# A change to a kernel

A Trainium2 kernel in Tile. Each change is traced through the code before it is run; then its result is given, and at the end why.

## The inputs

From the reference program:

~~~python
kernel_name = 'mk_flamingo_gated_d2_seqx_r4_f7d096'
~~~

The reference program's inputs, by name, type and shape:

~~~text
x: float32 [1, 2048, 256]
ctx_2048: float32 [1, 1601, 512]
mask_BxS2_if0: int32 [1, 1601]
mask_BxS2_ik0: int32 [1, 1601]
g_xattn: float32 [2]
g_ffn: float32 [2]
L0_xattn_W_in: float32 [256, 256]
L0_xattn_b_in: float32 [256]
L0_xattn_g_res: float32 [256]
L0_xattn_g_init: float32 [512]
L0_ffn_router_w: float32 [256, 8]
L0_ffn_router_b: float32 [8]
L0_ffn_w1: float32 [8, 256, 2048]
L0_ffn_w2: float32 [8, 1024, 256]
L1_xattn_b: float32 [1]
L1_ffn_rw1: float32 [256, 1024]
L1_ffn_rb1: float32 [1024]
L1_ffn_rw2: float32 [1024, 8]
L1_ffn_rb2: float32 [8]
L1_ffn_w1: float32 [8, 256, 1024]
L1_ffn_b1: float32 [8, 1024]
L1_ffn_w2: float32 [8, 1024, 256]
L1_ffn_b2: float32 [8, 256]
~~~

## The kernel

This version passes the check below. Parts that the changes do not touch are left out, as marked.

~~~python
import math
from contextlib import ExitStack
import numpy as np
import concourse.bass as bass
import concourse.tile as tile
from concourse import mybir
from concourse.bass import ds
F32 = mybir.dt.float32
F16 = mybir.dt.float16
I32 = mybir.dt.int32
AF = mybir.ActivationFunctionType
ALU = mybir.AluOpType
# ... lines 13 to 16 left out
P = 128
N = 2048
D = 256
NA = N // P
NP = NA // 2
# ... lines 22 to 25 left out
HC = H0 // P
T0 = NA + E - 1
T1 = 2 * NA + E - 1
# ... lines 29 to 32 left out
BL = [(0, 2), (2, 4), (6, 4), (10, 4), (14, 2)]
# ... lines 34 to 39 left out
NW = 14
# ... lines 41 to 47 left out
        self.at = {}
    def add(self, name, w):
        self.at[name] = (self.n, w)
        self.n += w
C32 = Cols()
for _n, _w in (("id", P), ("ti", P), ("on", P), ("L", P), ("seg", 2 * KC), ("s5", 5 * E), ("s9", 9 * E),
               ("pad", 1), ("e8", E), ("thr", NA), ("k", 40), ("dum", 1), ("sel", 4)):
    C32.add(_n, _w)
C16 = Cols()
for _n, _w in (("id", P), ("ti", P), ("ts", P), ("on", P), ("io", P), ("tok", NA), ("tkm", 2 * NA)):
    C16.add(_n, _w)
def constants():
# ... lines 60 to 75 left out
    put(a, C32, "thr", P * np.arange(NA)[None, :])
# ... lines 77 to 84 left out
    put(h, C16, "tok", k + P * np.arange(NA)[None, :])
    put(h, C16, "tkm", k + P * np.array([a0 + i for a0, na in BL for _ in range(2) for i in range(na)])[None, :] - N)
    return {"cst32": a, "cst16": h}
def body(tc, A, out, upto=4):
    nc = tc.nc
    V, S, G, T = nc.vector, nc.scalar, nc.gpsimd, nc.tensor
    with ExitStack() as root:
# ... lines 92 to 114 left out
        lg = const([P, NA, E], F32, "lg")
# ... lines 116 to 122 left out
        X = {}
        def xa(a):
            return X["t"][a // 2][:, a % 2, :]
# ... lines 126 to 149 left out
        def stats(pool, a, dst):
            s6 = pool.tile([P, 6], F32, name="s6", tag="s6", bufs=3)
            V.bn_stats(s6, xa(a))
            V.bn_aggr(dst[:, a, :], s6)
# ... lines 154 to 160 left out
        def split(dst, src, lo):
            if lo == "G":
                S.activation(src, src, AF.Copy, scale=WS)
                S.activation(dst[0], src, AF.Copy)
                G.tensor_sub(dst[1], src, dst[0])
# ... lines 166 to 168 left out
        def first_max(pool, lgv, tag, m, oh):
            n = lgv.shape[1]
            V.tensor_reduce(m, lgv, AX.X, ALU.max)
            q = pool.tile([P, 8, E], F32, name=f"{tag}q", tag=f"{tag}q")[:, 0:n]
            V.tensor_tensor(q, lgv, m[:, :, None].to_broadcast([P, n, E]), ALU.is_ge)
            V.tensor_tensor(q, q, k32("e8")[:, None, :].to_broadcast([P, n, E]), ALU.mult)
            w = pool.tile([P, 8], F32, name=f"{tag}w", tag=f"{tag}w")[:, 0:n]
            V.tensor_reduce(w, q, AX.X, ALU.max)
            V.tensor_tensor(oh.rearrange("p e a -> p a e"), q, w[:, :, None].to_broadcast([P, n, E]), ALU.is_equal)
        class Slots:
            def __init__(self, pool, tmp, psum, sizes, NT, tag):
                self.tmp, self.psum, self.sizes, self.NT, self.tag = tmp, psum, sizes, NT, tag
                self.n = sum(sizes)
                self.first = [sum(sizes[:g]) for g in range(len(sizes))]
                w = self.n + len(sizes)
                buf = pool.tile([P, E * w], F16, name=f"{tag}buf")
                self.buf = [buf[:, E * (c + g):E * (c + g + n + 1)] for g, (c, n) in enumerate(zip(self.first, sizes))]
# ... lines 186 to 195 left out
            def group(self, g):
                n, c0 = self.sizes[g], self.first[g]
# ... lines 198 to 211 left out
                V.tensor_reduce(rk, z.rearrange("p e a -> p a e"), AX.X, ALU.add)
# ... lines 213 to 217 left out
                for c in range(0, n, 4):
                    w = min(4, n - c)
                    V.tensor_tensor(self.ohr[:, c0 + c:c0 + c + w], k16("io")[:, None, :].to_broadcast([P, w, P]), self.tr[:, 1, s + 1 + c:s + 1 + c + w, None].to_broadcast([P, w, P]), ALU.is_equal)
# ... lines 221 to 225 left out
            def tiles(self, scr):
# ... lines 227 to 230 left out
                cmp = self.carve(E, NA)
                V.tensor_tensor(cmp, pt[:, :, None].to_broadcast([P, E, NA]), k32("thr")[:, None, :].to_broadcast([P, E, NA]), ALU.is_gt)
                te = self.carve(E)
                V.tensor_reduce(te, cmp, AX.X, ALU.add)
                self.si = self.carve(E)
                V.tensor_tensor_scan(self.si, k32("on")[:, 0:E], te, 0.0, ALU.mult, ALU.add)
# ... lines 237 to 239 left out
                for g, n in enumerate(self.sizes):
                    s = self.first[g] + g
                    z = self.carve(E, n + 1)
                    V.tensor_tensor(z, self.buf[g].rearrange("p (e a) -> p e a", e=E), se[:, :, None].to_broadcast([P, E, n + 1]), ALU.mult)
                    V.tensor_reduce(self.tf[:, s:s + n + 1], z.rearrange("p e a -> p a e"), AX.X, ALU.add)
                V.tensor_add(self.tf, self.tf, self.tr[:, 0])
            def oht(self, dst, g):
                n, s = self.sizes[g], self.first[g] + g + 1
                V.tensor_tensor(dst, k16("io")[:, None, 0:self.NT].to_broadcast([P, n, self.NT]), self.tf[:, s:s + n, None].to_broadcast([P, n, self.NT]), ALU.is_equal)
            def experts(self, keep):
                NT = self.NT
                ce = self.carve(NT, E)
                V.tensor_tensor(ce, k32("k")[:, 0:NT, None].to_broadcast([P, NT, E]), self.si[:, None, :].to_broadcast([P, NT, E]), ALU.is_ge)
                cf = self.carve(NT)
                V.tensor_reduce(cf, ce, AX.X, ALU.add)
                ek = keep.tile([P, NT], I32, name=f"{self.tag}ek")
                V.tensor_scalar(ek, cf, float(E - 1), None, ALU.min)
                return ek
            def places(self, keep):
                out_ = keep.tile([P, self.n], I32, name=f"{self.tag}posc")
                pf = self.carve(self.n)
                for g, n in enumerate(self.sizes):
                    s, c = self.first[g] + g + 1, self.first[g]
# ... lines 263 to 269 left out
        def slot_weights(slots, keep, pwf, oht, o3, scale, tag):
# ... lines 271 to 275 left out
            for c0, m in o3:
                for z in range(2):
                    G.tensor_tensor(m[:, :, z, :], oht(c0, m.shape[1]), p16[:, z, c0:c0 + m.shape[1], None].to_broadcast([P, m.shape[1], NT]), ALU.mult)
# ... lines 279 to 282 left out
            ws = keep.tile([P, NT], F32, name=f"{tag}ws")
# ... lines 284 to 289 left out
                return self.pool.tile([P, 512], F32, name=name, tag="stg", bufs=self.bufs)
# ... lines 291 to 313 left out
        def stage1(keep, wA):
            with ExitStack() as st:
                sp = Staging(st.enter_context(tc.tile_pool(name="w0s1", bufs=1)), 12)
                w1p = st.enter_context(tc.tile_pool(name="s1", bufs=1))
                w2p = st.enter_context(tc.tile_pool(name="s1b", bufs=2))
                w3p = st.enter_context(tc.tile_pool(name="s1c", bufs=3))
                ps2 = st.enter_context(tc.tile_pool(name="s1p", bufs=2, space=PSUM))
                ps1 = st.enter_context(tc.tile_pool(name="s1q", bufs=1, space=PSUM))
                cx = w1p.tile([P, NW, 2 * D], F32, name="cx")
# ... lines 323 to 331 left out
                def load(shape, src, name):
                    t = w1p.tile(shape, F32, name=name)
                    nc.sync.dma_start(t, src)
                    return t
                wu = w1p.tile([P, 512], F16, name="wu")
# ... lines 337 to 339 left out
                G.memset(mrow, 0)
# ... lines 341 to 345 left out
                bin_ = load([P, D], A["L0_xattn_b_in"].partition_broadcast(P), "bin_")
                def load_x(j0, j1):
                    for j in range(j0, j1):
                        nc.sync.dma_start(X["t"][j], rows2(A["x"][0], j))
# ... lines 350 to 353 left out
                G.memset(cx[96:P, NW - 1, :], 0.0)
# ... lines 355 to 360 left out
                load_x(2, NP)
# ... lines 362 to 365 left out
                gb = w1p.tile([P, D], F32, name="gb")
                G.tensor_scalar(gb, gin, tg[:, 0:1], BCO, ALU.mult, ALU.mult)
                G.tensor_scalar(bin_, bin_, tg[:, 0:1], None, ALU.mult)
                def weave(*threads):
                    threads = [list(t) for t in threads]
                    while any(threads):
                        for t in threads:
                            if t:
                                t.pop(0)()
                def run_all(*threads):
                    for t in threads:
                        for f in t:
                            f()
                def inv_sqrt(v, s1, s2, n, tag, out_, scale=None):
                    w, s, r, q = (w2p.tile([P, n], F32, name=f"{tag}{c}", tag=f"{tag}{c}") for c in "wsrq")
                    def first():
                        V.tensor_scalar(w, v(), s1, s2, ALU.mult, ALU.add)
                        S.activation(s, w, AF.Sqrt)
                    todo = [first, lambda: V.reciprocal(r, s), lambda: V.tensor_mul(q, w, r), lambda: V.tensor_mul(q, q, r),
                            lambda: V.tensor_scalar(q, q, -0.5, 1.5, ALU.mult, ALU.add)]
                    if scale is None:
                        return todo + [lambda: V.tensor_mul(out_, r, q)]
                    return todo + [lambda: V.scalar_tensor_tensor(out_, r, scale, q, ALU.mult, ALU.mult)]
# ... lines 389 to 396 stand in the diff
                def ctx_gain(g, h):
                    cv = cx[:, GR[g][0] + 2 * h:GR[g][0] + 2 * h + 2, 0:D]
                    G.tensor_tensor(cv, cv, gb[:, None, :].to_broadcast([P, 2, D]), ALU.mult)
                def ctx_norm(g):
                    g0, g1 = GR[g][0], GR[g][1] if g < 2 else NW
                    m = g1 - g0
                    ri = w2p.tile([P, m], F32, name="ri", tag=f"ri{m}")
                    def fill(f):
                        n = GR[f][1] - GR[f][0]
                        Ls[f] = w2p.tile([P, 4, P], F32, name="Ls", tag="Ls")
                        dts[f] = w2p.tile([P, 4, D], F32, name="dt", tag="dt", bufs=3)
                        V.tensor_tensor(Ls[f][:, 0:n], k32("L")[:, None, :].to_broadcast([P, n, P]), ri[:, GR[f][0] - g0:GR[f][1] - g0, None].to_broadcast([P, n, P]), ALU.mult)
                    return inv_sqrt(lambda: ss[:, g0:g1], 1.0 / (2 * D), EPS, m, f"c{m}", ri) + [lambda f=f: fill(f) for f in range(g, g + 1 if g < 2 else 4)]
                pds = {}
                def ctx_mm(g, h):
                    pd = pds[g, h] = ps2.tile([P, 2, D], F32, name="pd", tag="pd")
                    for i in range(2):
                        T.matmul(pd[:, i, :], Ls[g][:, 2 * h + i, :], cx[:, GR[g][0] + 2 * h + i, 0:D], start=True, stop=True)
                def ctx_out(g, h):
                    g0, g1 = GR[g]
                    dt_ = dts[g]
                    done = S.activation(dt_[:, 2 * h:2 * h + 2, :], pds.pop((g, h)), AF.Copy)
                    if 2 * h + 2 < g1 - g0:
                        return done
                    i0, i1 = g0, g1
# ... lines 422 to 424 left out
                    if g1 == NW:
# ... lines 426 to 429 left out
                wt = w1p.tile([P, 2, D], F32, name="wt")
                wg = w1p.tile([P, 2, D], F32, name="wg")
                ws_ = w1p.tile([P, 2], F32, name="ws_")
# ... lines 433 to 438 left out
                proj = [lambda: V.tensor_tensor(wg, wn, gr[:, None, :].to_broadcast([P, 2, D]), ALU.mult),
                        lambda: V.tensor_reduce(ws_, wg, AX.X, ALU.add),
# ... lines 441 to 444 left out
                plug = w1p.tile([P, NA], I32, name="plug")
                def plugs():
                    def tile_(shape, dt, name):
                        return w1p.tile(shape, dt, name=name)
# ... lines 449 to 452 left out
                    bf, ohh, ohl = tile_([P, 2, KC], F16, "bf"), tile_([P, KC, NA], F16, "ohh"), tile_([P, KC, P], F16, "ohl")
                    bd, bs, be, pl = tile_([P, NA], F16, "bd"), tile_([P, NA], F32, "bs"), tile_([P, NA], F16, "be"), tile_([P, NA], F32, "pl")
# ... lines 455 to 465 left out
                    def rows(c):
                        w = min(4, KC - c)
                        V.tensor_tensor(ohl[:, c:c + w], k16("io")[:, None, :].to_broadcast([P, w, P]), bf[:, 1, c:c + w, None].to_broadcast([P, w, P]), ALU.is_equal)
                    def place():
                        p = M["t"] = misc("pct")
                        for c in range(KC):
                            T.matmul(p[:, 0:NA], ohl[:, c, :], ohh[:, c, :], start=(c == 0), stop=(c == KC - 1))
                    def cumulate():
                        V.tensor_sub(be, bs, bd)
                        p = M["u"] = misc("pcu")
                        T.matmul(p[:, 0:NA], k16("ti"), bd, start=True, stop=False)
                        T.matmul(p[:, 0:NA], k16("on"), be, start=False, stop=True)
                    return [turn,
# ... lines 479 to 493 left out
                            lambda: V.tensor_tensor(ohh, k16("io")[:, None, 0:NA].to_broadcast([P, KC, NA]), bf[:, 0, :, None].to_broadcast([P, KC, NA]), ALU.is_equal),
                            lambda: rows(0), lambda: rows(4), lambda: rows(8), lambda: rows(12), place,
                            lambda: V.tensor_scalar(bd, M["t"][:, 0:NA], 1.0, None, ALU.min),
                            lambda: V.tensor_tensor_scan(bs, k32("on")[:, 0:NA], bd, 0.0, ALU.mult, ALU.add),
                            cumulate,
                            lambda: V.tensor_scalar(pl, M["u"][:, 0:NA], -1.0, 0.0, ALU.add, ALU.max),
                            lambda: V.tensor_scalar(plug, pl, float(NK - 1), None, ALU.min)]
                rwc = w1p.tile([P, 2, 32], F32, name="rwc")
                def router_weights():
                    prs = ps1.tile([P, 512], F32, name="prs", tag="misc")
                    for k in range(2):
                        T.matmul(prs[:, 0:E], k32("on"), rw[:, k, :], start=(k == 0), stop=(k == 1))
                    rws = w1p.tile([P, E], F32, name="rws")
                    V.memset(rwc, 0.0)
                    V.tensor_scalar(rws, prs[:, 0:E], 1.0 / D, None, ALU.mult)
                    V.tensor_tensor(rwc[:, :, 0:E], rw, rws[:, None, :].to_broadcast([P, 2, E]), ALU.subtract)
                mv = w1p.tile([P, NA, 2], F32, name="mv")
                mv2 = w1p.tile([P, NA, 2], F32, name="mv2")
                rg = w1p.tile([P, NA], F32, name="rg")
                def transposed(j, tag):
                    pt = ps2.tile([P, 2, 2, P], F32, name="pt", tag="pt")
                    for a in range(2):
                        for k in range(2):
                            T.transpose(pt[:, a, k, :], X["t"][j][:, a, P * k:P * k + P], ident)
                    xt = w2p.tile([P, 2, 2, P], F32, name=tag, tag="xt", bufs=4)
                    S.activation(xt, pt, AF.Copy)
# ... lines 520 to 526 stand in the diff
                    xts[j] = transposed(j, "xt1")
                def x_mm(j):
                    ph = phs[j] = ps2.tile([P, 2, D], F32, name="ph", tag="ph")
                    for b in range(2):
                        for k in range(2):
                            T.matmul(ph[:, b, :], xts[j][:, b, k, :], wt[:, k, :], start=(k == 0), stop=(k == 1))
                def x_add(j):
                    for b in range(2):
                        a = 2 * j + b
                        done = V.scalar_tensor_tensor(xa(a), phs[j][:, b, :], rg[:, a:a + 1], xa(a), ALU.mult, ALU.add)
                    return done
                slots = Slots(w1p, w2p, lambda name: ps1.tile([P, 512], F32, name=name, tag="misc"), G0, CAP0, "r0")
                m0 = w1p.tile([P, NA], F32, name="m0")
                r2 = w1p.tile([P, NA], F32, name="r2")
                plts = {}
                def gather(a):
                    G.indirect_dma_start(out=xa(a), out_offset=None, in_=dep[:, :], in_offset=bass.IndirectOffsetOnAxis(ap=plug[:, a:a + 1], axis=0), compute_op=ALU.add)
                def l_turn(j):
                    xts[j] = transposed(j, "xt2")
                def l_stats(a):
                    stats(w3p, a, mv2)
                def l_mm(g):
                    n, j0 = G0[g], slots.first[g] // 2
# ... lines 550 to 558 left out
                def l_gain(g):
                    a0, a1 = slots.first[g], slots.first[g] + G0[g]
                    return inv_sqrt(lambda: mv2[:, a0:a1, 1], 1.0, EPS, a1 - a0, f"l2{g}", r2[:, a0:a1])
                def l_pick(g):
                    a0, n = slots.first[g], G0[g]
                    lv = lg[:, a0:a0 + n, :]
                    V.tensor_tensor(lv.rearrange("p (q b) e -> p b q e", b=2), plts[g].rearrange("p b (q e) -> p b q e", e=32)[:, :, :, 0:E], r2[:, a0:a0 + n].rearrange("p (q b) -> p b q", b=2)[:, :, :, None].to_broadcast([P, 2, n // 2, E]), ALU.mult)
                    V.tensor_tensor(lv, lv, rb[:, None, :].to_broadcast([P, n, E]), ALU.add)
                    pick0(slots, g, m0)
                def l_out(g):
                    a0, n = slots.first[g], G0[g]
                    nb = w2p.tile([P, 8], F32, name="nb", tag="nb")[:, 0:n]
                    V.scalar_tensor_tensor(nb, mv2[:, a0:a0 + n, 0], -1.0, r2[:, a0:a0 + n], ALU.mult, ALU.mult)
                    for j in range(a0 // 2, (a0 + n) // 2):
                        xn = w2p.tile([P, 2, D], F32, name="xn2", tag="xn", bufs=3)
                        for b in range(2):
                            a = 2 * j + b
                            S.activation(xn[:, b, :], xa(a), AF.Identity, scale=r2[:, a:a + 1], bias=nb[:, a - a0:a - a0 + 1])
                        stored.append(nc.sync.dma_start(rows2(xn_d, j), xn))
# ... lines 578 to 585 left out
                        ctx_mm(g, h)
                        ctx_out(g, h)
                def squares(i0, i1):
                    for i in range(i0, i1):
                        ctx_square(i)
                def wl(n):
                    for _ in range(n):
                        if wloads:
                            wloads.pop(0)()
                def sp_(n=1):
                    for _ in range(n):
                        if splits:
                            splits.pop(0)()
                            wl(1)
                plug_ = plugs()
                pwu = ps1.tile([P, 512], F32, name="pwu", tag="plt")
                EN = mybir.EngineType
                with tc.manual_schedule(engines={EN.DVE, EN.Activation, EN.PE, EN.Pool, EN.SP}):
# ... lines 604 to 612 stand in the diff
                    dummies(DUM[1])
                    run_all(plug_[5:9])
                    squares(0, 2)
                    ctx_gain(0, 0)
                    run_all(xg_[1:])
                    squares(2, 4)
                    ctx_gain(0, 1)
                    run_all(proj[0:5])
                    c0 = ctx_norm(0)
                    c0[0]()
                    dummies(DUM[2])
                    proj[5]()
                    weave(c0[1:], plug_[9:13])
                    squares(4, 6)
                    ctx_gain(1, 0)
                    squares(6, 8)
                    ctx_gain(1, 1)
                    x_mm(0)
                    ctx_mm(0, 0)
                    ctx_mm(0, 1)
                    run_all(plug_[13:16])
                    c1 = ctx_norm(1)
                    c1[0]()
                    run_all(plug_[16:18])
                    run_all(c1[1:])
                    squares(8, 10)
                    ctx_gain(2, 0)
                    squares(10, 12)
                    ctx_gain(2, 1)
                    ctx_out(0, 0)
                    ctx_out(0, 1)
                    squares(12, 14)
                    ctx_gain(3, 0)
# ... lines 646 to 715 stand in the diff
            return Q0, stored, rt
        def finish():
            for j in range(NP):
# ... lines 719 to 724 stand in the diff
            first_max(slots.tmp, lg[:, a], "a0", m[:, a], slots.one_hot(g))
            slots.group(g)
        def route0(slots, pool, keep, m, gen):
            n, NT = NA, slots.NT
            slots.tiles(pool.tile([P, 1024], F32, name="scr0"))
            oht = pool.tile([P, n, NT], F16, name="oht0")
            o2 = pool.tile([P, n, NT], F16, name="o20")
            px = slots.psum("px")
            for g, c0 in enumerate(slots.first):
                cs = slice(c0, c0 + G0[g])
                slots.oht(oht[:, cs], g)
                V.tensor_tensor(o2[:, cs], oht[:, cs], k16("tok")[:, cs, None].to_broadcast([P, G0[g], NT]), ALU.mult)
                for c in range(c0, c0 + G0[g]):
                    T.matmul(px[:, 0:NT], slots.ohr[:, c, :], o2[:, c, :], start=(c == 0), stop=(c == n - 1))
            idx = keep.tile([P, NT], I32, name="idx")
            routed = V.tensor_copy(idx, px[:, 0:NT])
            with tc.issue_after(routed.ins):
                ek = slots.experts(keep)
            if not gen:
                overflow(slots.si, NT)
            dl = pool.tile([P, n, E], F32, name="dl")
            sc = pool.tile([P, n], F32, name="sc0")
            with tc.issue_after(routed.ins):
                V.tensor_tensor(dl, lg, m[:, :, None].to_broadcast([P, n, E]), ALU.subtract)
                S.activation(dl, dl, AF.Exp)
                V.tensor_reduce(sc, dl, AX.X, ALU.add)
                V.reciprocal(sc, sc)
                V.tensor_scalar(sc, sc, tg[:, 2:3], PS, ALU.mult, ALU.mult)
            o3 = pool.tile([P, n, 2, NT], F16, name="o30")
            wsl = slot_weights(slots, keep, sc, lambda c, k: oht[:, c:c + k], [(0, o3)], 1.0 / (PS * WS), "w0")
            return idx, ek, wsl, slots.places(keep), routed
        def moe0(l0, rt, wA, wB, sp, W0, NT, tag, extra, stored):
            mp = l0.enter_context(tc.tile_pool(name="m0" + tag, bufs=1))
            m2 = l0.enter_context(tc.tile_pool(name="m0b" + tag, bufs=2))
            U = {}
            idx, ek, wsl, posc, routed = rt
# ... lines 761 to 763 left out
            def quarter(q):
                wq.append(Quarter(q, wA, wB, sp))
                todo.extend(lambda e=e: wq[q].unit(e, "VG"[e % 2]) for e in range(E))
            todo, kt = [], []
            wq = [W0] if W0 else []
            if not W0:
                quarter(0)
                while todo:
                    todo.pop(0)()
            def fetch(k):
                evs[k] = nc.values_load(ek[0:1, k:k + 1], engines=[PE], min_val=0, max_val=E - 1)
                xg = m2.tile([P, D], F32, name="xg", tag="xg", bufs=3)
                G.indirect_dma_start(out=xg, out_offset=None, in_=xn_d[:, :], in_offset=bass.IndirectOffsetOnAxis(ap=idx[:, k:k + 1], axis=0))
# ... lines 777 to 782 left out
                xs.append(t)
                ya.append(mp.tile([P, D], F32, name=f"ya{k}"))
# ... lines 785 to 817 left out
            for i in range(len(items) + 2):
                if i < len(items):
# ... lines 820 to 824 left out
                    if k == 2 and q == NQ - 1:
                        U["u1"] = [load_u1(wA, sp, 0, "w1t", todo, True), None]
                        U["u2"] = [[load_u2(wA, sp, 0, 0, "w2t", todo), None], [None, None]]
                        todo[:] = [f for pair in zip(todo[:E], todo[E:]) for f in pair]
                    for _ in range(1 if q < NQ - 1 and k % 2 else 2 if q == NQ - 1 else 0):
                        if todo and k > 2:
                            with tc.issue_after(routed.ins):
                                todo.pop(0)()
                    if (q, k) == (1, 3) and not tag:
                        with tc.issue_after(stored.ins):
                            for j in range(NP):
                                nc.sync.dma_start(rows2(x1_d, j), X["t"][j])
# ... lines 837 to 845 left out
            assert not todo
            for a in range(NA):
                G.indirect_dma_start(out=xa(a), out_offset=None, in_=y_d[0:NT * P, :], in_offset=bass.IndirectOffsetOnAxis(ap=posc[:, a:a + 1], axis=0), compute_op=ALU.add)
            return U
        def load_u1(pool, sp, hh, tag, todo, mix=False):
# ... lines 851 to 856 left out
            todo += [lambda e=e: unit(e) for e in range(E)]
            return t
        def load_u2(pool, sp, hh, r, tag, todo, lo="V"):
# ... lines 860 to 864 left out
            todo += [lambda e=e: unit(e) for e in range(E)]
            return t
        def keys_prep(xp):
            KT = xp.tile([P, NH, KT_ * P], F16, name="KT")
            Vt = xp.tile([P, KT_, D], F32, name="Vt")
            def emit(pa, m2, sp):
# ... lines 871 to 885 left out
                def one_hot():
                    koh = [sp("koh").bitcast(F16).rearrange("p (c t) -> p c t", t=P) for _ in range(2)]
                    for c in range(0, KC, 4):
                        w = min(4, KC - c)
                        V.tensor_tensor(koh[c // 8][:, c % 8:c % 8 + w], k16("io")[:, None, :].to_broadcast([P, w, P]), H["kf"][:, 1, c:c + w, None].to_broadcast([P, w, P]), ALU.is_equal)
                    ksl = t1([P, KC, 2, KT_], F16, "ksl")
                    for z in range(2):
                        V.tensor_tensor(ksl[:, :, z, :], k16("io")[:, None, 0:KT_].to_broadcast([P, KC, KT_]), H["kf"][:, 0, :, None].to_broadcast([P, KC, KT_]), ALU.is_equal)
                    V.tensor_tensor(ksl[:, :, 0, :], ksl[:, :, 0, :], k16("tok")[:, 0:KC, None].to_broadcast([P, KC, KT_]), ALU.mult)
# ... lines 895 to 915 left out
                def fill(k):
                    kg = sp("kg")
                    G.indirect_dma_start(out=kg, out_offset=None, in_=A["ctx_2048"][0], in_offset=bass.IndirectOffsetOnAxis(ap=H["kidx"][:, k:k + 1], axis=0))
                    kc = sp("kc").bitcast(F16).rearrange("p (h c d) -> p h c d", c=4, d=HD)
                    kv = kg[:, 0:D].rearrange("p (h d) -> p h d", d=HD)
                    G.tensor_copy(kc[:, :, 0, :], kv)
                    G.tensor_sub(kc[:, :, 1, :], kv, kc[:, :, 0, :])
                    G.tensor_copy(kc[:, :, 2, :], kc[:, :, 0, :])
                    G.memset(kc[:, :, 3, :], 0.0)
                    G.memset(kc[:, :, 3, 0:2], 1.0)
                    G.tensor_copy(kc[:, :, 3, 2:4], H["b16"][:, None, :, k].to_broadcast([P, NH, 2]))
                    G.tensor_copy(Vt[:, k, :], kg[:, D:])
# ... lines 928 to 933 left out
                todo = [slots, one_hot, index]
                for k in range(KT_):
                    todo += [lambda k=k: fill(k), lambda k=k: turn(k, 0), lambda k=k: turn(k, 4)]
                return todo
            return KT, Vt, emit
        def attend_packed(ctx, KT, Vt, R, idle):
            kp = ctx.enter_context(tc.tile_pool(name="a1", bufs=1))
# ... lines 941 to 946 left out
            for i in range(4):
# ... lines 948 to 950 left out
                m32s.append(t)
            mv3 = kp.tile([P, NA, 2], F32, name="mv3")
            QTs = {}
            def queries(qb):
                todo = []
                a0, na = BL[qb]
# ... lines 957 to 959 left out
                def head():
                    for a in range(a0, a0 + na):
                        stats(k2, a, mv3)
                    r = rsqrt_v(k2, mv3[:, a0:a0 + na, 1], EPS, na, "l3")
                    V.tensor_scalar(r, r, HD ** -0.5, None, ALU.mult)
                    nb = k2.tile([P, na], F32, name="nb3", tag="nb3")
                    V.scalar_tensor_tensor(nb, mv3[:, a0:a0 + na, 0], -1.0, r, ALU.mult, ALU.mult)
                    hold["r"], hold["nb"] = r, nb
                def prep(i):
                    a = a0 + i
                    lo = V if qb < 2 else G
                    q32 = k2.tile([P, NH, HD], F32, name="q32", tag="q32")
                    r, nb = hold["r"][:, i:i + 1], hold["nb"][:, i:i + 1]
                    lo.tensor_scalar(q32.rearrange("p h d -> p (h d)"), xa(a), r, nb, ALU.mult, ALU.add)
                    qc = k2.tile([P, NH, 3, HD], F16, name="qc", tag="qc")
                    S.activation(qc[:, :, 0:2, :], xa(a).rearrange("p (h d) -> p h d", d=HD)[:, :, None, :].to_broadcast([P, NH, 2, HD]), AF.Identity, scale=r, bias=nb)
# ... lines 976 to 982 left out
                def maxima(i, h):
                    sa = pA.tile([P, 512], F32, name="sa", tag="A")
                    T.matmul(sa, QT[0:96, h, P * i:P * i + P], KT[0:96, h, :], start=True, stop=True)
                    V.tensor_reduce(hold[i][:, h:h + 1], sa, AX.X, ALU.max, negate=True)
# ... lines 987 to 993 left out
                todo.append(head)
                for i in range(na):
                    todo.append(lambda i=i: prep(i))
                for g in range(2):
                    for i in range(na):
                        for h in range(4 * g, 4 * g + 4):
                            todo.append(lambda i=i, h=h: maxima(i, h))
                        todo.append(lambda i=i, g=g: turn(i, g))
                return todo
# ... lines 1003 to 1008 left out
            def score(qb, g, k):
                QT, n = QTs[qb], P * BL[qb][1]
                for t in range(2):
# ... lines 1012 to 1017 left out
                    if k == 1:
                        ps = k2.tile([P, 2, QB], F32, name="ps", tag="ps")[:, :, 0:n]
                        G.tensor_add(ps, pes[qb, g, 0, t], pe)
                        sums[qb, g, t] = ps
                    elif k > 1:
                        ps = sums[qb, g, t]
                        G.tensor_add(ps, ps, pe)
            def weigh(qb, g, k):
# ... lines 1026 to 1032 left out
                if k == KT_ - 1:
                    ot = k2.tile([P, QB], F32, name="ot", tag="ot")[:, 0:n]
                    S.activation(ot, pos_.pop((qb, g)), AF.Copy)
                    late.append((qb, g, ot))
            def wind_up(qb, g, ot):
                a0, na = BL[qb]
# ... lines 1039 to 1041 left out
                    T.matmul(pl[HD * j:HD * (j + 1), :], k32("on")[:, 0:HD], sums[qb, g, j // 2][:, j % 2, :], start=True, stop=True, tile_position=(0, HD * j))
# ... lines 1043 to 1053 left out
                on = k2.tile([P, 4, 4, HD], F32, name="on", tag="on", bufs=1)[:, 0:na]
                V.tensor_tensor(on, qo.rearrange("p i (j d) -> p i j d", d=HD), rl.rearrange("p (i j) -> p i j", j=4)[:, :, :, None].to_broadcast([P, na, 4, HD]), ALU.mult)
                for i in range(na // 2):
                    xv = X["t"][a0 // 2 + i][:, :, P * g:P * g + P]
# ... lines 1058 to 1079 left out
        def attend_any(ctx):
            gp = ctx.enter_context(tc.tile_pool(name="g1", bufs=1))
            g2 = ctx.enter_context(tc.tile_pool(name="g2", bufs=2))
# ... lines 1083 to 1094 left out
            for c in range(KC):
                n = min(P, NK - P * c)
                kg = g2.tile([P, 2 * D], F32, name="kgg", tag="kgg")
# ... lines 1098 to 1105 left out
            mvg = gp.tile([P, NA, 2], F32, name="mvg")
            for a in range(NA):
                stats(g2, a, mvg)
            r = rsqrt_v(gp, mvg[:, :, 1], EPS, NA, "lg")
            V.tensor_scalar(r, r, HD ** -0.5, None, ALU.mult)
            for a in range(NA):
                q32 = g2.tile([P, D], F32, name="qg", tag="qg")
                V.tensor_scalar(q32, xa(a), mvg[:, a, 0:1], r[:, a:a + 1], ALU.subtract, ALU.mult)
# ... lines 1114 to 1116 left out
                qT = g2.tile([P, 2, P], F32, name="qT", tag="qT")
                V.tensor_copy(qT, pt)
                og = g2.tile([P, D], F32, name="og", tag="og")
                for h in range(NH):
# ... lines 1121 to 1125 left out
                    L = g2.tile([P, NKP], F32, name="Lg", tag="Lg")
                    V.scalar_tensor_tensor(L, sc_.rearrange("p a b -> p (a b)")[:, 0:NKP], kany, am, ALU.mult, ALU.add)
                    nm = g2.tile([P, 1], F32, name="nm", tag="nm")
                    V.tensor_reduce(nm, L, AX.X, ALU.max, negate=True)
                    ls = g2.tile([P, 1], F32, name="ls", tag="ls")
                    S.activation(L, L, AF.Exp, bias=nm, accum_out=ls)
                    V.reciprocal(ls, ls)
                    PT_ = g2.tile([P, KC, P], F32, name="PTg", tag="PTg", bufs=1)
# ... lines 1134 to 1143 left out
                V.scalar_tensor_tensor(xa(a), og, tg[:, 1:2], xa(a), ALU.mult, ALU.add)
        class Router:
            def __init__(self, ctx, keep, NT, tag):
                rp = ctx.enter_context(tc.tile_pool(name="b1" + tag, bufs=1))
# ... lines 1148 to 1150 left out
                self.lg1 = rp.tile([P, NA, E], F32, name="lg1")
                self.g1 = rp.tile([P, 2, 2, H0], F16, name="g1")
                self.g2 = rp.tile([P, HC, 32], F32, name="g2")
# ... lines 1154 to 1156 left out
                self.mv4 = rp.tile([P, NA, 2], F32, name="mv4")
                self.NT, self.tag = NT, tag
                self.slots = Slots(rp, self.r2, lambda name: self.pT.tile([P, 512], F32, name=name, tag="T"), [2 * na for _, na in BL], NT, "r1" + tag)
                self.pw = rp.tile([P, 2 * NA], F32, name="pw")
            def setup(self):
                r2 = self.r2
                g1, g2, br = self.g1, self.g2, self.br
                def first():
                    G.memset(g2, 0.0)
                    G.memset(self.ones, 1.0)
                    nc.sync.dma_start(g2[:, :, 0:E], A["L1_ffn_rw2"].rearrange("(c p) e -> p c e", p=P))
                    V.tensor_scalar(g2, g2, 0.5 / WS, None, ALU.mult)
                    nc.sync.dma_start(self.rb2, A["L1_ffn_rb2"].partition_broadcast(P))
                    b32 = self.scratch("b32")[0:33]
                    G.memset(b32, 0.0)
                    for r in (0, 32):
                        nc.sync.dma_start(b32[r:r + 1, :], A["L1_ffn_rb1"][None, :])
                    V.tensor_scalar(br, b32, WS, None, ALU.mult)
                    V.scalar_tensor_tensor(br[32:33], b32[32:33], WS, br[32:33], ALU.mult, ALU.subtract)
                    zr = self.scratch("zr")[:, 0:D]
                    G.memset(zr, 0.0)
                    nc.sync.dma_start(xm_d[N:N + P, :], zr)
                    nc.sync.dma_start(acc[N:N + P, :], zr)
                def part(k):
                    s = self.scratch("g1s")
                    nc.sync.dma_start(s, A["L1_ffn_rw1"][P * k:P * (k + 1), :])
                    for c in range(0, H0, 512):
                        split([g1[:, w, k, c:c + 512] for w in range(2)], s[:, c:c + 512], "G")
                return [first, lambda: part(0), lambda: part(1)]
            def block(self, qb):
                r2, pT, pA, mv4 = self.r2, self.pT, self.pA, self.mv4
                a0, na = BL[qb]
                n = P * na
                asl = slice(a0, a0 + na)
                H = {}
                def head():
                    for a in range(a0, a0 + na):
                        stats(r2, a, mv4)
# ... lines 1195 to 1198 left out
                    for jj in range(na // 2):
                        nc.sync.dma_start(rows2(acc, a0 // 2 + jj), X["t"][a0 // 2 + jj])
                def prep(jj):
                    j = a0 // 2 + jj
                    xn = r2.tile([P, 2, D], F32, name="xn4", tag="xn4")
                    for b in range(2):
                        i = 2 * jj + b
                        S.activation(xn[:, b, :], xa(2 * j + b), AF.Identity, scale=H["r"][:, i:i + 1], bias=H["nb"][:, i:i + 1])
# ... lines 1207 to 1216 left out
                def chunk(c):
                    xT = H["xT"]
                    ph = pA.tile([P, QB], F32, name="ph", tag="A")[:, 0:n]
                    T.matmul(ph, self.br[:, P * c:P * c + P], self.ones[:, 0:n], start=True, stop=False)
                    mm3(ph, [[self.g1[:, w, k, P * c:P * c + P] for k in range(2)] for w in range(2)], [[xT[:, x, k, 0:n] for k in range(2)] for x in range(2)], start=False)
# ... lines 1222 to 1226 left out
                def batch(b):
                    pg = pT.tile([P, QB], F32, name="pg", tag="T")[:, 0:n]
                    for q in range(4):
                        c = 4 * b + q
                        T.matmul(pg[32 * q:32 * q + 32, :], self.g2[:, c, :], H[c], start=True, stop=True, tile_position=(0, 32 * q))
# ... lines 1232 to 1236 left out
                def last():
# ... lines 1238 to 1241 left out
                    V.tensor_reduce(lr, pt.rearrange("p i (q e) -> p i e q", q=4)[:, :, 0:E, :], AX.X, ALU.add)
                    V.tensor_tensor(self.lg1[:, asl, :], lr, self.rb2[:, None, :].to_broadcast([P, na, E]), ALU.add)
                todo = [head] + [lambda jj=jj: prep(jj) for jj in range(na // 2)]
                for c in range(HC):
                    todo.append(lambda c=c: chunk(c))
                    if c == 4:
                        todo.append(lambda: batch(0))
# ... lines 1249 to 1257 left out
                def weight():
                    pw = self.pw[:, 2 * a0:2 * (a0 + na)]
# ... lines 1260 to 1266 left out
                todo += [lambda: batch(1), last, pick, lambda: self.slots.group(qb), weight]
                return todo
            def finish(self, keep):
# ... lines 1270 to 1274 left out
                for g0, g1 in parts:
                    c0 = slots.first[g0]
                    k = sum(slots.sizes[g0:g1])
                    m = self.scratch("oh2").bitcast(F16)[:, 0:k * 2 * NT].rearrange("p (c z k) -> p c z k", z=2, k=NT)
                    ohp.append((c0, m))
                    for g in range(g0, g1):
                        n, c = slots.sizes[g], slots.first[g]
                        v = m[:, c - c0:c - c0 + n]
                        slots.oht(v[:, :, 1, :], g)
                        V.tensor_tensor(v[:, :, 0, :], v[:, :, 1, :], k16("tkm")[:, c:c + n, None].to_broadcast([P, n, NT]), ALU.mult)
# ... lines 1285 to 1291 left out
                idx = keep.tile([P, NT], I32, name="idx1")
                routed = V.tensor_tensor(idx, xf, px[:, 0:NT], ALU.add)
                ek = slots.experts(keep)
# ... lines 1295 to 1297 left out
                wsl = slot_weights(slots, keep, self.pw, lambda c, k: dict(ohp)[c][:, :, 1, :], o3, 1.0 / PS, "w1")
                wsw = keep.tile([P, NT], F32, name="wsw")
                V.tensor_scalar(wsw, wsl, 1.0 / WS, None, ALU.mult)
                return idx, ek, wsl, wsw, routed
        def moe1(st, rt, U, wA, NT, tag):
            wC = st.enter_context(tc.tile_pool(name="wC" + tag, bufs=1))
            idx, ek, wsl, wsw, routed = rt
            mp = st.enter_context(tc.tile_pool(name="m1" + tag, bufs=1))
# ... lines 1306 to 1310 left out
            def fetch(k, hh):
# ... lines 1312 to 1319 left out
                if hh == 0:
                    xg = m2.tile([P, D], F32, name="xg", tag="xg", bufs=2 if tag else 3)
                    G.indirect_dma_start(out=xg, out_offset=None, in_=xm_d[:, :], in_offset=bass.IndirectOffsetOnAxis(ap=idx[:, k:k + 1], axis=0))
# ... lines 1323 to 1346 left out
            def down(k, hh):
# ... lines 1348 to 1357 left out
                G.indirect_dma_start(out=acc[:, :], out_offset=bass.IndirectOffsetOnAxis(ap=idx[:, k:k + 1], axis=0), in_=yb, in_offset=None, compute_op=ALU.add)
            items = [(k, hh) for hh in range(2) for k in range(NT)]
            todo = []
            fetch(0, 0)
            for i in range(len(items) + 2):
                if i < len(items):
# ... lines 1364 to 1366 left out
                    if i == 2:
                        u1[1] = load_u1(wC, sp, 1, "u11", todo)
                        u2[1] = [load_u2(wC, sp, 1, r, "u21", todo) for r in range(2)]
                    if 2 <= i and todo:
                        with tc.issue_after(routed.ins):
                            todo.pop(0)()
# ... lines 1373 to 1377 left out
        def run(gen):
            tag = "g" if gen else ""
            with ExitStack() as base:
                keep = base.enter_context(tc.tile_pool(name="keep" + tag, bufs=1))
                wA = base.enter_context(tc.tile_pool(name="wA" + tag, bufs=1))
                with ExitStack() as mid:
                    xp = mid.enter_context(tc.tile_pool(name="xp" + tag, bufs=1))
                    X["t"] = [xp.tile([P, 2, D], F32, name=f"x{j}") for j in range(NP)]
                    W0 = KT = Vt = emit = stored = None
                    if gen:
                        for j in range(NP):
                            nc.sync.dma_start(X["t"][j], rows2(x1_d, j))
                        with ExitStack() as rs:
                            rp = rs.enter_context(tc.tile_pool(name="rt0", bufs=1))
                            pps = rs.enter_context(tc.tile_pool(name="rt0p", bufs=2, space=PSUM))
                            slots = Slots(rp, rp, lambda name: pps.tile([P, 512], F32, name=name, tag="rt"), G0, T0, "q0")
                            m0 = rp.tile([P, NA], F32, name="m0")
                            for g in range(len(G0)):
                                pick0(slots, g, m0)
                            rt = route0(slots, rp, keep, m0, True)
                    else:
                        W0, stored, rt = stage1(keep, wA)
                        V.tensor_scalar(kany, ktot, 0.5, None, ALU.is_gt)
                        kfew = keep.tile([1, 1], F32, name="kfew")
# ... lines 1402 to 1408 left out
                    with ExitStack() as l0:
                        wB = l0.enter_context(tc.tile_pool(name="wB" + tag, bufs=1))
                        sp = Staging(l0.enter_context(tc.tile_pool(name="w0s" + tag, bufs=1)), 6)
                        U = moe0(l0, rt, wA, wB, sp, W0, T0 if gen else CAP0, tag, emit, stored)
                    if upto == 2:
                        return finish()
                    with ExitStack() as ax:
# ... lines 1416 to 1419 left out
                        R = Router(ax, keep, T1 if gen else CAP1, tag)
                        if gen:
# ... lines 1422 to 1425 left out
                            todo = []
                            U["u2"][0][1] = load_u2(wA, sp, 0, 1, "w2t", todo)
                            for f in todo:
# ... lines 1429 to 1432 left out
                        else:
                            idle = R.setup()
                            U["u2"][0][1] = load_u2(wA, sp, 0, 1, "w2t", idle, "G")
                            attend_packed(ax, KT, Vt, R, idle)
                        rt = R.finish(keep)
                    if upto == 3:
                        return finish()
                moe1(base, rt, U, wA, T1 if gen else CAP1, tag)
# ... lines 1441 to 1469 left out
~~~

## The check

Each version is built for the chip and then run in the instruction-level simulator with its race detector on. The run must end, and the outputs must be finite and agree with the reference within bounds. A version can fail by a data race, a semaphore race, a deadlock, NaN or inf, wrong values, a read of memory that it has not written, or a refusal by the build. The simulator fills memory that was never written with NaN and refuses most reads of bytes that still belong to an earlier tile. Tile gives a tile its slot at its first write; tiles of one tag take their slots in the order in which the code first writes them, while other ready work may be reordered; a deadlock over slots is found when the kernel is built.

## Change 1, to the kernel above

~~~diff
--- before.py
+++ after.py
@@ -389,8 +389,8 @@
                 ss = w1p.tile([P, NW], F32, name="ss")
                 GR = [(0, 4), (4, 8), (8, 12), (12, NW)]
                 Ls, dts = {}, {}
-                def add_bias(j):
-                    G.tensor_tensor(X["t"][j], X["t"][j], bin_[:, None, :].to_broadcast([P, 2, D]), ALU.add)
+                def add_bias(j, eng=G):
+                    eng.tensor_tensor(X["t"][j], X["t"][j], bin_[:, None, :].to_broadcast([P, 2, D]), ALU.add)
                 def ctx_square(i):
                     jk = w2p.tile([P, 2 * D], F16, name="jk", tag="jk")
                     S.activation(jk, cx[:, i, :], AF.Square, accum_out=ss[:, i:i + 1])
@@ -520,7 +520,16 @@
                     return xt
                 xts, phs = {}, {}
                 def x_stats(a0, a1):
-                    return [lambda a=a: stats(w3p, a, mv) for a in range(a0, a1)]
+                    todo, s6 = [], {}
+                    def first(a):
+                        s6[a] = w3p.tile([P, 6], F32, name="s6", tag="s6")
+                        V.bn_stats(s6[a], xa(a))
+                    for a in range(a0, a1 + 1):
+                        if a < a1:
+                            todo.append(lambda a=a: first(a))
+                        if a > a0:
+                            todo.append(lambda a=a: V.bn_aggr(mv[:, a - 1, :], s6[a - 1]))
+                    return todo
                 def x_gain(a0, a1):
                     return inv_sqrt(lambda: mv[:, a0:a1, 1], 1.0 + EPS, EPS * EPS, a1 - a0, "l1", rg[:, a0:a1], tg[:, 0:1])
                 def x_turn(j):
@@ -604,9 +613,9 @@
                     dummies(DUM[0])
                     run_all(plug_[0:4])
                     xs_ = x_stats(0, 4)
-                    run_all(xs_[0:2])
+                    run_all(xs_[0:3])
                     x_turn(0)
-                    run_all(plug_[4:5], xs_[2:4])
+                    run_all(plug_[4:5], xs_[3:])
                     x_turn(1)
                     xg_ = x_gain(0, 4)
                     xg_[0]()
@@ -646,70 +655,81 @@
                     x_mm(1)
                     ctx_mm(1, 0)
                     ctx_mm(1, 1)
-                    run_all(plug_[18:21])
+                    run_all(plug_[18:21], x_stats(4, 6))
                     c2 = ctx_norm(2)
                     c2[0]()
                     x_add(0)
                     ctx_out(1, 0)
-                    weave(c2[1:])
+                    run_all(c2[1:])
                     x_turn(2)
                     ctx_out(1, 1)
+                    plug_[21]()
                     dummies(DUM[3])
                     wl(WL[0])
                     ctx(2)
                     ctx(3)
                     wl(12 - WL[0])
                     x_add(1)
-                    run_all(plug_[21:])
-                    run_all(x_stats(4, 8))
-                    run_all(x_gain(4, 8))
+                    add_bias(0)
+                    add_bias(1)
+                    run_all(plug_[22:24], x_stats(6, 8))
                     x_turn(3)
-                    for j in range(4):
-                        add_bias(j)
                     x_mm(2)
+                    g1 = x_gain(4, 8)
+                    weave(g1, plug_[24:])
+                    add_bias(2)
+                    add_bias(3)
                     x_mm(3)
+                    router_weights()
+                    x_turn(4)
+                    for a in range(4):
+                        gather(a)
                     run_all(x_stats(8, 12))
-                    x_turn(4)
                     x_turn(5)
-                    x_add(2)
-                    run_all(x_gain(8, 12))
-                    add_bias(4)
-                    add_bias(5)
+                    g2 = x_gain(8, 12)
+                    g2[0]()
                     x_mm(4)
-                    x_add(3)
-                    run_all(x_stats(12, 16))
-                    run_all(x_gain(12, 16))
+                    weave(g2[1:], x_stats(12, 16))
                     x_turn(6)
                     x_turn(7)
-                    add_bias(6)
-                    add_bias(7)
                     x_mm(5)
+                    g3 = x_gain(12, 16)
+                    g3[0]()
+                    x_add(2)
+                    gather(4)
+                    gather(5)
+                    run_all(g3[1:])
+                    sp_(1)
+                    x_add(3)
+                    gather(6)
+                    gather(7)
+                    x_mm(6)
+                    for j in range(4, NP):
+                        add_bias(j, V)
                     x_add(4)
-                    sp_()
-                    x_mm(6)
-                    x_add(5)
-                    sp_()
+                    gather(8)
+                    gather(9)
                     x_mm(7)
-                    x_add(6)
-                    sp_()
-                    x_add(7)
-                    router_weights()
-                    for a in range(NA):
-                        gather(a)
-                    sp_()
                     g = 0
                     for a in range(NA):
                         l_stats(a)
                         if a % 2:
                             l_turn(a // 2)
+                        if a in (1, 3, 5):
+                            j = 5 + a // 2
+                            x_add(j)
+                            gather(2 * j)
+                            gather(2 * j + 1)
                         if a in (7, 11, 15):
                             run_all(l_gain(g))
                             l_mm(g)
                             l_pick(g)
                             g += 1
-                        sp_()
+                        if a in SPA:
+                            sp_()
+                rt = route0(slots, w1p, keep, m0, False)
+                with tc.issue_after(rt[4].ins):
                     sp_(24)
-                rt = route0(slots, w1p, keep, m0, False)
                 for g in range(len(G0)):
                     l_out(g)
                 stored = stored[-1]
@@ -719,6 +739,7 @@
                 nc.sync.dma_start(rows2(acc, j), X["t"][j])
         G0 = (8, 4, 4)
         WL = (6,)
+        SPA = (0, 2, 4, 6, 8, 9, 10, 11, 12, 13, 14)
         DUM = (30, 10, 24, 6)
         def pick0(slots, g, m):
             a = slice(slots.first[g], slots.first[g] + G0[g])
~~~

### Trace

**Step 1. Inventory of the hunks.**
- `add_bias(j, eng=G)`: the engine becomes a parameter; buffers `X["t"][j]` and `bin_`.
- `x_stats`: `bn_stats` and `bn_aggr` are staggered; `w3p` tag `s6`, output `mv`.
- Start of the manual block: slices of `xs_` become `[0:3]` and `[3:]`.
- Large hunk: new order of `plug_`, `x_stats`, `x_gain`, `x_turn`, `x_mm`, `x_add`, `add_bias`, `gather`, `router_weights` and `sp_`. Tags `ph`, `pt`, `xt`, `misc`, `l1*`, `s6` and `stg` are touched. `sp_(24)` moves behind `route0` under `issue_after(rt[4].ins)`.
- New constant `SPA`.

**Step 2. The staggered statistics.** For `x_stats(0, 4)` the list is: a=0 gives first0; a=1 first1, aggr0; a=2 first2, aggr1; a=3 first3, aggr2; a=4 aggr3. That is eight entries. `xs_[0:3]` runs first0, first1, aggr0, and `xs_[3:]` runs the other five, before `xg_[0]()` reads `mv[:, 0:4, 1]`. At most two `s6` tiles live at once against `bufs=3`. `s6[a - 1]` is looked up when the lambda runs, after `first(a-1)` stored it. For `x_stats(4, 6)` the list is first4, first5, aggr4, aggr5. Each aggregate reads its own statistics tile, and Tile puts the same-engine wait on that read.

**Step 3. Coverage of `plug_`.** Before, the calls were `[18:21]` and `[21:]`. After, they are `[18:21]`, `plug_[21]`, `[22:24]` and `[24:]`. Nothing is lost or repeated. The printed tail has eleven entries: ohh, four rows, place, min, scan, cumulate, pl, plug. Lines 479 to 493 are left out; one entry per line would put `place` at 21 and `cumulate` at 24, which agrees with the slicing. Sequence order holds in any case.

**Step 4. The one-slot tag `misc`.** Could `place` hold the bank while another user is ordered in front of its reader? Between `plug_[21]()` and `plug_[22:24]` stand `dummies`, `wl`, `ctx(2)`, `ctx(3)`, `x_add(1)` and two `add_bias`. `ctx_mm` uses `pd`, and the visible `pwu` uses `plt`. The min entry then reads `M["t"]`, cumulate takes the slot, and pl reads it. `router_weights` comes after `weave(g1, plug_[24:])`, so its `prs` waits only for an earlier Vector read. The body of `dummies` is left out. No cycle is seen.

**Step 5. Slots of `ph`, two banks.** Tiles 2 and 3 fill both slots. `x_mm(4)` is now traced before `x_add(2)`, so TensorE stops there until a later-traced Vector read. Does Vector need TensorE work behind `x_mm(4)` first?
- Vector after `router_weights()` and before `x_add(2)`: `x_stats(8, 12)`, the first op of g2, `weave(g2[1:], x_stats(12, 16))`, the first op of g3.
- g2's reciprocal needs g2's `Sqrt`. Scalar issues it after the copies of turns 4 and 5 but before those of turns 6 and 7. The transposes of 4 and 5 precede `x_mm(4)` on TensorE.
- g3's `tensor_scalar` needs `mv` and its `l1w` slot. With two slots, g3 takes g1's, freed by g1's `Sqrt`.
- g3's own `Sqrt` sits behind turn 7, but `x_add(2)` does not need it; it reads `phs[2]` and rg columns 4 and 5 from g1.
So `x_add(2)` proceeds and frees the slot.

**Step 6. The next `ph` waits.** `x_mm(5)` waits for `x_add(3)`. In front of that add is `run_all(g3[1:])`, whose reciprocal needs Scalar behind turn 7; both turns precede `x_mm(5)` on TensorE, so this is open once `x_add(2)` has run. `x_mm(6)` waits for `x_add(4)`. In front of it are the Vector biases on X 4 to 7, whose earlier readers, turns 4 to 7, precede `x_mm(5)`. `x_add(4)` needs only `x_mm(4)`. `x_mm(7)` waits for `x_add(5)`, now inside the loop at a=1. Vector first runs `l_stats(0)`, a split, and `l_stats(1)`. These need gathers 0 and 1, not `l_turn(0)`, which sits behind `x_mm(7)`. `x_add(6)` at a=3 needs `x_mm(6)`; `x_add(7)` at a=5 needs `x_mm(7)`, freed at a=1. The first l step in which Vector itself reads a TensorE result is the group work at a=7, after all adds.

**Step 7. Tag `xt`, four slots.** Turns 4 to 7 take the slots of turns 0 to 3, released by mm0 to mm3, all earlier on TensorE. `l_turn(0)` to `l_turn(3)` need mm4 to mm7, all traced earlier. The dictionary entry `xts[j]` is overwritten only after `x_mm(7)` was traced, so no product picks up an xt2 tile by name.

**Step 8. Values in X.** The transposes and first statistics need x without bias. X0 and X1: turns and stats precede `add_bias`. X2: `x_stats(4, 6)` and turn 2 precede. X3: `x_stats(6, 8)` and turn 3 precede `add_bias(3)`. X4 to X7: stats up to 15 and turns to 7 precede the Vector biases. Every index gets exactly one bias. x_add runs as 0, 1, 2, 3, 4, then j = 5+a//2 = 5, 6, 7. Gathers are 0–3, 4–5, 6–7, 8–9, then 10–11, 12–13, 14–15: sixteen, each after its bias and add.

**Step 9. First reads after the early gathers.** `l_stats(10)` comes at a=10, while gather 10 was traced at a=1; `l_stats(14)` follows gather 14 from a=5. `plug` is complete before `gather(0)`. The last rows of `dep` come from `ctx(2)` and `ctx(3)`, both traced earlier; how line 426 onward orders the final store is left out. A DMA accumulate needs earlier accesses of the same bytes complete; the Trainium skill's page on DMA bandwidth and descriptors says to wait for their semaphore. X tiles are tracked, so `x_add` to gather to `bn_stats` gets such waits. Two gathers of one j touch different halves.

**Step 10. Operands of moved work.** `add_bias` on Vector has two SBUF inputs, both from partition 0, so the different-quadrant pairing does not arise. `router_weights` writes `rwc` before any l step; its reader is presumably in the omitted part of `l_mm`, which is traced later.

**Step 11. Splits.** Former calls in the block were 4 + 16 = 20, then up to 24. New calls are 1 + 11 = 12, then up to 24; guards stop at an empty list. Twelve loads against twelve `stg` slots are unchanged, and each later load follows a split. The total of `splits` is left out; only a total above 36 would leave work behind. `rt[4]` is `routed`, whose `.ins` `route0` already uses. Nothing in `route0` reads the split weights, so the added edge closes no ring, and the splits stay within the staging pool's lifetime. `SPA` is bound before `run` is called, like `WL`.

**Step 12. Weighing.** The riskiest new access is the first write of `x_mm(4)` to a `ph` slot that a later-traced `x_add(2)` frees. It closes because `g2[0]()` is issued before the blocked product, and no Vector work in front of the add needs turns 6 or 7. Early gathers also keep their data order. The residue is in unseen lines: the split bodies and the `dep` store. The forecast is a pass.

Verdict before the run: it passes the check (chance of passing: 83 in 100).

### Result

The version passed the check.

## Why change 1 passed

A near version deadlocked:

~~~text
DeadlockException: Deadlock detected!
Tile s1_715 (needed by I-716, InstDMACopy from kernel.py::303) is waiting for a slot of tag 'stg' of pool 'w0s1' (bufs=12); all of that tag's slots are held by s1_480, s1_484, s1_486, s1_505, s1_507, s1_511, s1_513, s1_671, s2_482, s2_488, s2_509, s2_515.
Tile ph_681 (needed by I-682, InstMatmult from kernel.py::541) is waiting for a slot of tag 'ph' (without tag= or offset=, a tile's tag is its name) of pool 's1p' (bufs=2); all of that tag's slots are held by ph_609, ph_645.
If the tiles on a line above must be live at the same time, raise bufs= for their tag or give some of them another tag.
[cut]
~~~

From that version to this one:

~~~diff
--- before.py
+++ after.py
@@ -681,4 +681,5 @@
                     add_bias(3)
                     x_mm(3)
+                    router_weights()
                     x_turn(4)
                     for a in range(4):
@@ -704,5 +705,4 @@
                     gather(7)
                     x_mm(6)
-                    router_weights()
                     for j in range(4, NP):
                         add_bias(j, V)
~~~

The place where it could most easily have broken is a ring between TensorE and Vector over the two `ph` slots. `x_mm(6)` needs the slot of tile 4, which only `x_add(4)` frees. The rule comes from the code: inside `manual_schedule` each engine keeps the written order, so nothing Vector must finish before `x_add(4)` may depend on TensorE work behind `x_mm(6)`.

The near version broke this. It called `router_weights()` right after `x_mm(6)`. Its `prs` matmuls then stood behind the blocked product, while `V.tensor_scalar(rws, prs[:, 0:E], ...)` stood on Vector before `x_add(4)`. The message shows `ph_681` waiting while `ph_609` and `ph_645` are held. These are likely tiles 6, 4 and 5. The full `stg` line is likely a consequence, since the stalled engines no longer run the splits that free staging tiles.

Here `router_weights()` follows `x_mm(3)`, whose slot is freed by the earlier `x_add(1)`, so the `prs` matmuls stand ahead of `x_mm(4)` on TensorE, and the Vector read of `prs` waits for nothing behind a blocked product. Between `x_mm(6)` and `x_add(4)` Vector has only the biases, whose tiles are last read on TensorE by turns 4 to 7, all before `x_mm(5)`.

On a chip. No chip run of this version is shown, and a pass in the simulator leaves that open.

The trace in hindsight. Steps 5 and 6 decided it: they list most of the Vector work in front of the adds that free a `ph` slot for a later product. Step 4 checked only the `misc` slot of `prs`, so the placement of `router_weights()` was never named as the danger.

Step 5 is false in "freed by g1's `Sqrt`": `V.tensor_mul(q, w, r)` reads `w` later. That read is earlier on Vector than g3, so the conclusion stands. Step 12 credits `g2[0]()` being "issued before the blocked product"; what counts is that its `Sqrt` precedes the Scalar copies of turns 6 and 7.

The counts 8, 11, 20, 12 and 36 hold. Steps 3, 4, 9, 10 and 11 rested partly on left-out lines; the pass settles them for the simulator only.

To carry over. When a helper with a matmul and a Vector read of its result is moved in a fixed per-engine order, check that its matmul is not behind a product waiting for a PSUM slot that a later Vector instruction frees.
